# A change to a kernel

A Trainium2 kernel in raw Bass for eight cores. Each change is traced through the code before it is run; then its result is given, and at the end why.

## The inputs

From the reference program:

~~~python
kernel_name = 'mk_recurrent_d1_jaxref_r8_1c3831'
~~~

The reference program's inputs, by name, type and shape, before any split over the cores:

~~~text
L0_attn_x: float32 [32, 256, 128]
L0_attn_rel_pos: float32 [16, 256]
L0_attn_in_proj_w: float32 [384, 128]
L0_attn_in_proj_b: float32 [384]
L0_attn_out_w: float32 [128, 128]
L0_attn_out_b: float32 [128]
L0_attn_w1: float32 [512, 128]
L0_attn_b1: float32 [512]
L0_attn_w2: float32 [128, 512]
L0_attn_b2: float32 [128]
L0_attn_ln1_g: float32 [128]
L0_attn_ln1_b: float32 [128]
L0_attn_ln2_g: float32 [128]
L0_attn_ln2_b: float32 [128]
L0_ffn_W_r: float32 [128, 128]
L0_ffn_W_k: float32 [128, 128]
L0_ffn_W_v: float32 [128, 128]
L0_ffn_mu_r: float32 [128]
L0_ffn_mu_k: float32 [128]
~~~

## The kernel

This version passes the check below. Parts that the changes do not touch are left out, as marked.

~~~python
from contextlib import ExitStack
import numpy as np
import concourse.bass as bass
from concourse import mybir
CORES = 8
ALL_BATCHES, SEQ, EMB, HEADS = 32, 256, 128, 16
BATCHES = ALL_BATCHES // CORES
PAIRS = BATCHES // 2
LAST, LATE = BATCHES - 1, BATCHES - 2
HEAD_DIM = EMB // HEADS
TILE = 128
TT = SEQ // TILE
HIDDEN = 4 * EMB
FT = HIDDEN // TILE
EPS = 1e-5
BOTH_SCALE, BOTH_OFFSET = 1 + EPS, EPS * EPS
MASKED = -1e30
QSCALE = HEAD_DIM ** -0.5
HALF = HEADS // 2
GROUP = 4
ROWS = 32
GROUPS = HEADS // GROUP
ALL_GROUPS = BATCHES * GROUPS
WHOLE_GROUPS = LAST * GROUPS
SCORES = TILE + SEQ
UNITS = 3
PARTS = 6
PART_UNITS = 2
QUERY_ORDER = (1, 0)
SQUARE = 32
TURN_LAG = 1
VALUE_LAG = 2
THIRD_BY_VECTOR = (1, 4, 8, 11)
HELD = 4
WARM_PRODUCTS = 11
C_ID = 0
C_WQ = C_ID + EMB
C_WK_ATT = C_WQ + EMB
C_BQ = C_WK_ATT + EMB
C_BK = C_BQ + 1
# ... lines 41 to 44 left out
C_MR = C_L2 + 1
C_MK = C_MR + 1
C_BV = C_MK + 1
C_B1 = C_BV + 1
C_MASK = C_B1 + FT
C_MIX = C_MASK + GROUPS
C_WV_ATT = C_MIX
C_WR = C_WV_ATT + EMB
C_WK = C_WR + EMB
C_WV = C_WK + EMB
C_MLP = C_WV + EMB
C_WO = C_MLP
C_W1 = C_WO + EMB
C_W2 = C_W1 + HIDDEN
C_BO = C_W2 + HIDDEN
C_B2 = C_BO + EMB
C_ALL = C_B2 + EMB
F32 = mybir.dt.float32
BF16 = mybir.dt.bfloat16
ALU = mybir.AluOpType
ACT = mybir.ActivationFunctionType
def group_heads(grp):
    return [grp // 2 * HALF + 2 * j + grp % 2 for j in range(GROUP)]
def first_step(b):
    return (b + 1) * GROUPS - 1 + VALUE_LAG
def gated_block(nc, x, consts, rel_qk, out):
    with ExitStack() as ctx:
        def sb(name, shape, dt=F32):
            return ctx.enter_context(nc.sbuf_tensor(name, shape, dt))
        def sem(name):
            return ctx.enter_context(nc.semaphore(name))
# ... lines 76 to 87 left out
        negmean = sb("negmean", [128, BATCHES, TT])
        xn0 = sb("xn0", [128, BATCHES, TT, EMB])
        xh = sb("xh", [128, 2, TT, EMB])
        xn0T = sb("xn0T", [128, BATCHES, SEQ + 1])
        xn1T = sb("xn1T", [128, BATCHES, SEQ])
        vst = sb("vst", [128, BATCHES, TT, HEADS, 32])
# ... lines 94 to 125 left out
        bank = {name: ctx.enter_context(nc.psum_tensor(name, [128, 512], F32))
                for name in ("psS0", "psS1", "psS2", "psS3", "psB0", "psB1", "psP", "psQ")}
        s_x = [sem(f"s_xin{b}") for b in range(BATCHES)]
        s_cqk, s_cmix, s_cmlp = sem("s_cqk"), sem("s_cmix"), sem("s_cmlp")
        s_relA = [sem(f"s_relA{grp}") for grp in range(GROUPS)]
        s_bq, s_fill, s_vfill, s_idle = sem("s_bq"), sem("s_fill"), sem("s_vfill"), sem("s_idle")
        s_stats, s_mv, s_lna, s_rstd = sem("s_stats"), sem("s_mv"), sem("s_lna"), sem("s_rstd")
        s_negmean, s_xh = sem("s_negmean"), sem("s_xh")
        s_xn0 = [sem(f"s_xnorm{b}") for b in range(BATCHES)]
        s_xhps, s_xn0ps, s_xn1T, s_xn0T = sem("s_xhps"), sem("s_xn0ps"), sem("s_xn1T"), sem("s_xn0T")
        s_qps, s_kaps, s_q = sem("s_qps"), sem("s_kaps"), sem("s_q")
        s_kT, s_first, s_km = sem("s_kT"), sem("s_first"), sem("s_km")
# ... lines 138 to 163 left out
        def col(c):
            return cst[:, c:c + 1]
        def spread(c):
            return cst[:, c:c + EMB].unsqueeze(1).to_broadcast([128, TT, EMB])
        def thirds(g):
            by_vector = sum(done <= g for done in THIRD_BY_VECTOR)
            return (s_again2, by_vector) if g in THIRD_BY_VECTOR else (s_less2, g + 1 - by_vector)
        def chains(s):
            return [(b, s - first_step(b)) for b in range(LAST) if -2 <= s - first_step(b) <= 1]
        def part_tiles(m):
            if m < GROUPS:
                return [(m, 1, slice(0, SEQ))]
            first = 2 * (m - GROUPS)
            return [(first + w, 0, slice(w * TILE, (w + 1) * TILE)) for w in range(2)]
        def part_score(m):
            flat = score[:].rearrange("p a g s -> p (a g s)")
            size = GROUP * SEQ
            return flat[:, m % 3 * size:(m % 3 + 1) * size].rearrange("p (g s) -> p g s", g=GROUP)
        def part_prob(m, i):
            n = PART_UNITS * m + i
            return prob[:, n // UNITS, n % UNITS]
        def part_rel(grp, j, t):
            return relA[:, GROUP * grp + j, SEQ - (t + 1) * TILE:SEQ]
        def head_index(grp, j):
            return (WHOLE_GROUPS + grp) * GROUP + j
        XH_BANK = ["psB0", "psQ", "psP", "psP"]
        XN0_BANK = ["psP", "psQ", "psP", "psP"]
        QK_BANK = [None, "psQ", "psB1", "psB1"]
        V_BANK = ["psP", "psP"]
        MIX_K_BANK = ["psP", "psP"]
        MIX_R_BANK = ["psQ", "psB1"]
        MIX_Y_BANK = ["psQ", "psB1"]
        BIAS_BANK = "psQ"
        ATTEND_BANK = ["psP", "psQ", "psP"]
        MIDDLE_BANK = ["psP", "psP", "psP"]
        UP_BANK = [("psP", "psQ"), ("psP", "psQ"), ("psS1", "psS2")]
        DOWN_BANK = ["psP", "psP", "psP"]
        TILE_ATTEND_BANK = {1: "psS0", 0: "psS3"}
        TILE_MIDDLE_BANK = {1: "psS0", 0: "psQ"}
        TILE_UP_BANK = {1: ("psB0", "psB1"), 0: ("psS2", "psS0")}
        TILE_DOWN_BANK = {1: "psS1", 0: "psS3"}
        def q_source(b):
            return bank["psQ" if b == 0 else QK_BANK[b]][:, 0:SEQ]
        def k_source(b):
            return bank["psB1"][:, 0:SEQ] if b == 0 else bank[QK_BANK[b]][:, SEQ:2 * SEQ]
        block = ctx.enter_context(nc.Block())
        @block.sync
        def _(sp):
            xv = x.rearrange("b (t p) e -> b p t e", p=TILE)
            ov = out.rearrange("b (t p) e -> b p t e", p=TILE)
            def load_x(b):
                sp.dma_start(xin[:, b], xv[b]).then_inc(s_x[b], 16)
            def load_rel(grp):
                rows = slice(grp * GROUP, (grp + 1) * GROUP)
                sp.dma_start(relA[:, rows], rel_qk[:, rows]).then_inc(s_relA[grp], 16)
            def store_out(b):
                sp.wait_ge(s_yo[b], 1)
                sp.dma_start(ov[b], yo[:, b % 2]).then_inc(s_out[b], 16)
            def store_half(k, t):
                sp.wait_ge(s_halves, k + 1)
                sp.dma_start(ov[LAST, :, t], yo[:, LAST % 2, t]).then_inc(s_out[LAST], 16)
            load_x(0)
            sp.dma_start(cst[:, 0:C_MIX], consts[:, 0:C_MIX]).then_inc(s_cqk, 16)
            load_x(1)
            load_rel(0)
            load_x(2)
            load_x(3)
            sp.dma_start(cst[:, C_MIX:C_MLP], consts[:, C_MIX:C_MLP]).then_inc(s_cmix, 16)
            for grp in range(1, GROUPS):
                load_rel(grp)
            sp.dma_start(cst[:, C_MLP:C_ALL], consts[:, C_MLP:C_ALL]).then_inc(s_cmlp, 16)
            for b in range(LAST):
                store_out(b)
            for k, t in enumerate(QUERY_ORDER):
                store_half(k, t)
            for b in range(BATCHES):
                sp.wait_ge(s_out[b], 16 * TT if b == LAST else 16)
        @block.gpsimd
        def _(pool):
            def power(b0, b1, n):
                pool.wait_ge(s_lna, n)
                nc.gpsimd.tensor_tensor(rstd[:, :, b0:b1], lna[:, :, b0:b1], neghalf[:, :, b0:b1],
                                        ALU.pow).then_inc(s_rstd, 1)
            def norm0(b):
                pool.wait_ge(s_rstd, min(b + 2, 4))
                pool.wait_ge(s_negmean, min(b + 1, 3))
                for t in range(TT):
                    ins = nc.gpsimd.tensor_scalar(xn0[:, b, t], xin[:, b, t], negmean[:, b, t:t + 1],
                                                  rstd[:, 0, b, t:t + 1], ALU.add, ALU.mult)
                ins.then_inc(s_xn0[b], 1)
            def keys_apart(b):
                first = 0 if b else 1
                pool.wait_ge(s_kT, b + 1)
                shape = [128, GROUPS - first, SEQ]
                nc.gpsimd.tensor_tensor(kM[:, b, first:GROUPS], kT[:, b].unsqueeze(1).to_broadcast(shape),
                                        cst[:, C_MASK + first:C_MASK + GROUPS].unsqueeze(2).to_broadcast(shape),
                                        ALU.mult).then_inc(s_km, 1)
            def differences(p):
                pool.wait_ge(s_xn0T, 2 * p + 2)
                if p:
                    pool.wait_ge(s_xk, p)
                    pool.wait_ge(s_xr, p)
                both = slice(2 * p, 2 * p + 2)
                nc.gpsimd.tensor_tensor(dx[:], xn0T[:, both, 1:SEQ + 1], xn0T[:, both, 0:SEQ],
                                        ALU.subtract).then_inc(s_dx, 1)
            def square(p):
                pool.wait_ge(s_krelu, p + 1)
                nc.gpsimd.tensor_tensor(krelu[:], krelu[:], krelu[:], ALU.mult).then_inc(s_kact, 1)
            def less_max(g):
                pool.wait_ge(s_max, GROUP * g + 2)
                for t, keys in enumerate((slice(0, TILE), slice(TILE, SCORES))):
                    rows = score[:, g % 2, 0:2, keys]
                    top = negmax[:, GROUP * g:GROUP * g + 2, t].unsqueeze(2).to_broadcast(list(rows.shape))
                    ins = nc.gpsimd.tensor_tensor(rows, top, rows, ALU.subtract)
                ins.then_inc(s_less01, 1)
# ... lines 279 to 286 left out
            def tile_power(k, t):
                pool.wait_ge(s_tvar, k + 1)
                nc.gpsimd.tensor_tensor(lnb[:, 1, t:t + 1], lnb[:, 0, t:t + 1], neghalf[:, 0, 0, 0:1],
                                        ALU.pow).then_inc(s_tln, 1)
            def residual(b):
                pool.wait_ge(s_bo, 1)
                pool.wait_ge(s_xn0[b], 1)
                if b:
                    pool.wait_ge(s_x1, TT * b)
                bias = bo[:].unsqueeze(1).to_broadcast([128, TT, EMB])
                nc.gpsimd.tensor_tensor(xb[:], xn0[:, b], bias, ALU.add).then_inc(s_xb, 1)
            def power2(b):
                pool.wait_ge(s_var2, b + 1)
                nc.gpsimd.tensor_tensor(lnb[:, 1], lnb[:, 0], neghalf[:, 0, 0], ALU.pow).then_inc(s_ln2, 1)
            def norm2(b):
                nc.gpsimd.tensor_scalar(lnb[:, 2], mv2[:, :, 0], -1.0, 1.0, ALU.mult, ALU.mult).then_inc(s_mean2, 1)
                pool.wait_ge(s_ln2, b + 1)
                pool.wait_ge(s_mean2, b + 1)
                if b:
                    pool.wait_ge(s_x2Tps, b)
                for t in range(TT):
                    ins = nc.gpsimd.tensor_scalar(xh2[:, t], x1[:, b % 2, t], lnb[:, 2, t:t + 1],
                                                  lnb[:, 1, t:t + 1], ALU.add, ALU.mult)
                ins.then_inc(s_xh2, 1)
            def without_down(b):
                pool.wait_ge(s_cmlp, 16)
                if b < LAST:
                    pool.wait_ge(s_x1, TT * (b + 1))
                else:
                    pool.wait_ge(s_tx1, TT)
                nc.gpsimd.tensor_tensor(x1b[:], x1[:, b % 2], spread(C_B2), ALU.add).then_inc(s_x1b, 1)
# ... lines 318 to 323 left out
            def finish(b):
                pool.wait_ge(s_gy, b + 1)
                pool.wait_ge(s_base, b + 1)
                if b >= 2:
                    pool.wait_ge(s_out[b - 2], 16)
                nc.gpsimd.tensor_tensor(yo[:, b % 2], gy[:], base[:, b % 2], ALU.add).then_inc(s_yo[b], 1)
            nc.gpsimd.memset(neghalf[:], -0.5).then_inc(s_fill, 1)
            nc.gpsimd.memset(xn0T[:, :, 0:1], 0.0).then_inc(s_fill, 1)
            nc.gpsimd.memset(vst[:, 1:BATCHES], 0.0).then_inc(s_fill, 1)
            pool.wait_ge(s_fill, 3)
            pool.wait_ge(s_vfill, 1)
            for i in (1, 0):
                pool.wait_ge(s_lna, 1)
                nc.gpsimd.tensor_tensor(rstd[:, i, 0], lna[:, i, 0], neghalf[:, i, 0], ALU.pow).then_inc(s_rstd, 1)
            for gg in range(2):
                column = vst[:].rearrange("p s t (m g) w -> p (s t m) g w", g=2)[:, :, gg, 16 + 8 * gg:17 + 8 * gg]
                nc.gpsimd.memset(column, 1.0).then_inc(s_fill, 1)
            power(1, 2, 2)
            norm0(1)
            pool.wait_ge(s_cqk, 16)
            keys_apart(0)
            for s in range(WHOLE_GROUPS):
                if s in (6, 10):
                    keys_apart(s // GROUPS + 1)
                if s in (7, 11):
                    power2(s // GROUPS - 1)
                    norm2(s // GROUPS - 1)
                less_max(s)
                if s == 0:
                    power(2, BATCHES, 3)
                if s == 1:
                    norm0(2)
                    norm0(3)
                if s == 2:
                    differences(0)
                    keys_apart(1)
                if s == 5:
                    square(0)
                if s == 7:
                    differences(1)
                if s == 8:
                    without_down(0)
                if s == 11:
                    square(1)
                if s in (5, 9):
                    residual(s // GROUPS - 1)
            part_less_max(0)
            without_down(1)
            finish(0)
            part_less_max(1)
            residual(LATE)
            part_less_max(2)
            finish(1)
            part_less_max(3)
            power2(LATE)
            part_less_max(4)
            part_less_max(5)
            norm2(LATE)
            residual(LAST)
            without_down(LATE)
            for k, t in enumerate(QUERY_ORDER):
                tile_power(k, t)
            without_down(LAST)
            finish(LATE)
        @block.scalar
        def _(act):
            def turned(b):
                act.wait_ge(s_xhps, b + 1)
                if b:
                    act.wait_ge(s_xn0ps, b + 1)
                nc.scalar.activation(xn1T[:, b], bank[XH_BANK[b]][:, 0:SEQ], ACT.Identity, scale=col(C_G1),
                                     bias=col(C_L1)).then_inc(s_xn1T, 1)
            def turned0(b):
                act.wait_ge(s_fill, 2)
                act.wait_ge(s_xn0ps, b + 1)
                nc.scalar.activation(xn0T[:, b, 1:SEQ + 1], bank[XN0_BANK[b]][:, SEQ:2 * SEQ],
                                     ACT.Copy).then_inc(s_xn0T, 1)
            def queries(b):
                act.wait_ge(s_qps, b + 1)
                if b:
                    act.wait_ge(s_kaps, b + 1)
                nc.scalar.activation(qT[:, b], q_source(b), ACT.Identity, scale=QSCALE, bias=bqs[:]).then_inc(s_q, 1)
            def keys(b):
                nc.scalar.activation(kT[:, b], k_source(b), ACT.Identity, bias=col(C_BK)).then_inc(s_kT, 1)
            def values(p):
                act.wait_ge(s_vps, p + 1)
                dst = vst[:, 2 * p:2 * p + 2].rearrange("p s t h w -> p (s t h w)")
                dst = bass.AP(dst.tensor, dst.offset,
                              [list(dst.ap[0]), [64, 2 * TT * HEADS // 2], [32 + HEAD_DIM, 2], [1, HEAD_DIM]])
                nc.scalar.activation(dst, bank[V_BANK[p]][:].rearrange("p (m g w) -> p m g w", g=2, w=HEAD_DIM),
                                     ACT.Copy).then_inc(s_v, 1)
            def relu_k(p):
                act.wait_ge(s_kps, p + 1)
                if p:
                    act.wait_ge(s_yps, p)
                nc.scalar.activation(krelu[:], bank[MIX_K_BANK[p]][:], ACT.Relu, scale=0.5).then_inc(s_krelu, 1)
            def tanh_r(p):
                act.wait_ge(s_rps, p + 1)
                nc.scalar.activation(thr[:, p], bank[MIX_R_BANK[p]][:], ACT.Tanh, scale=0.5).then_inc(s_thr, 1)
            def tanh_y(p):
                act.wait_ge(s_y2, p + 1)
                if p:
                    act.wait_ge(s_gate, p)
                nc.scalar.activation(thy[:], thr[:, p], ACT.Tanh).then_inc(s_thy, 1)
            def less_max(g, j, done):
                n = GROUP * g + j
                act.wait_ge(s_max, n + 1)
                for t, keys in enumerate((slice(0, TILE), slice(TILE, SCORES))):
                    rows = score[:, g % 2, j, keys]
                    ins = nc.scalar.activation(rows, rows, ACT.Identity, scale=-1.0, bias=negmax[:, n, t:t + 1])
                ins.then_inc(done, 1)
            def exponentiate(g, i):
                act.wait_ge(s_turned, UNITS * g + i + 1)
                if g >= HELD:
                    act.wait_ge(s_pv, g // 2 - 1)
                nc.scalar.activation(prob[:, g % HELD, i], bank[f"psB{i % 2}"][:], ACT.Exp).then_inc(s_prob, 1)
            def take_middle(b):
                act.wait_ge(s_x2Tps, b + 1)
                if b:
                    act.wait_ge(s_upps, 2 * b)
                nc.scalar.activation(xmT[:], bank[MIDDLE_BANK[b]][:, 0:SEQ], ACT.Identity, scale=col(C_G2),
                                     bias=col(C_L2)).then_inc(s_xmT, 1)
# ... lines 446 to 454 left out
            def part_less_max(m, j):
                act.wait_ge(s_pmax, GROUP * m + j + 1)
                for grp, t, keys in part_tiles(m):
                    rows = part_score(m)[:, j, keys]
                    n = head_index(grp, j)
                    ins = nc.scalar.activation(rows, rows, ACT.Identity, scale=-1.0, bias=negmax[:, n, t:t + 1])
                ins.then_inc(s_pless23, 1)
            def part_exponentiate(m, i):
                act.wait_ge(s_pturned, PART_UNITS * m + i + 1)
                act.wait_ge(s_pv, (WHOLE_GROUPS - HELD + (PART_UNITS * m + i) // UNITS) // 2 + 1)
                nc.scalar.activation(part_prob(m, i), bank[f"psB{i}"][:], ACT.Exp).then_inc(s_pprob, 1)
            def tile_middle(k, t):
                act.wait_ge(s_upps, 2 * LAST)
                act.wait_ge(s_tmid, k + 1)
                nc.scalar.activation(xmT[:, t * TILE:(t + 1) * TILE], bank[TILE_MIDDLE_BANK[t]][:, 0:TILE], ACT.Identity,
                                     scale=col(C_G2), bias=col(C_L2)).then_inc(s_txmT, 1)
            def tile_hidden(k, t):
                act.wait_ge(s_dnps, LAST)
                act.wait_ge(s_tup, 2 * k + 1)
                for i in range(2):
                    ins = nc.scalar.activation(hT[:, i, t * TILE:(t + 1) * TILE],
                                               bank[TILE_UP_BANK[t][0]][:, i * TILE:(i + 1) * TILE], ACT.Relu,
                                               bias=col(C_B1 + i))
                ins.then_inc(s_th, 1)
            act.wait_ge(s_fill, 1)
            nc.scalar.activation(warm[:], neghalf[:, 0, 0, 0:1], ACT.Exp)
            act.wait_ge(s_cqk, 16)
            turned(0)
            act.wait_ge(s_bq, 1)
            queries(0)
            act.wait_ge(s_kaps, 1)
            act.wait_ge(s_first, 1)
            keys(0)
            for s in range(WHOLE_GROUPS):
                g = s - TURN_LAG
                if s == 0:
                    turned0(0)
                    turned(1)
                    turned0(1)
                if s == 4:
                    turned(3)
                    turned0(3)
                if s == 5:
                    tanh_r(0)
                if s == 6:
                    queries(2)
                    keys(2)
                if s == 8:
                    take_middle(0)
                if s == 9:
                    hidden(0, 1)
                if s == 10:
                    queries(3)
                    keys(3)
                if g >= 0:
                    exponentiate(g, 0)
                    if s == 10:
                        relu_k(1)
                    exponentiate(g, 1)
                if s == 1:
                    queries(1)
                    keys(1)
                if s == 8:
                    tanh_y(0)
                if s not in THIRD_BY_VECTOR:
                    less_max(s, 2, s_less2)
                if s == 1:
                    act.wait_ge(s_fill, 5)
                    values(0)
                if s == 4:
                    relu_k(0)
                if s == 8:
                    hidden(0, 0)
                if g >= 0 and s % 2 == 0:
                    exponentiate(g, 2)
                less_max(s, 3, s_less3)
                if s % 2 == 1:
                    exponentiate(g, 2)
                if s == 2:
                    turned(2)
                    turned0(2)
                if s == 5:
                    values(1)
            g = WHOLE_GROUPS - 1
            tanh_r(1)
            take_middle(1)
            exponentiate(g, 0)
            exponentiate(g, 1)
            part_less_max(0, 2)
            hidden(1, 0)
            exponentiate(g, 2)
            part_less_max(0, 3)
            hidden(1, 1)
            for m in range(1, PARTS - 1):
                part_exponentiate(m - 1, 0)
                part_exponentiate(m - 1, 1)
                part_less_max(m, 2)
                part_less_max(m, 3)
                if m == 1:
                    tanh_y(1)
# ... lines 555 to 568 left out
        def _(dve):
            def token_stats(b):
                dve.wait_ge(s_x[b], 16)
                for t in range(TT):
                    ins = nc.vector.bn_stats(stats[:, b, t], xin[:, b, t])
                ins.then_inc(s_stats, 1)
            def token_means(b):
                dve.wait_ge(s_stats, b + 1)
                for t in range(TT):
                    ins = nc.vector.bn_aggr(mv[:, b, t], stats[:, b, t])
                ins.then_inc(s_mv, 1)
            def norm_args(b0, b1):
                dve.wait_ge(s_mv, b1)
                v = mv[:, b0:b1, :, 1]
                nc.vector.tensor_scalar(lna[:, 1, b0:b1], v, BOTH_SCALE, BOTH_OFFSET, ALU.mult, ALU.add)
                nc.vector.tensor_scalar(lna[:, 0, b0:b1], v, EPS, None, ALU.add).then_inc(s_lna, 1)
                nc.vector.tensor_scalar(negmean[:, b0:b1], mv[:, b0:b1, :, 0], -1.0, None,
                                        ALU.mult).then_inc(s_negmean, 1)
            def norm1(b):
                if b >= 2:
                    dve.wait_ge(s_xhps, b - 1)
                for t in range(TT):
                    ins = nc.vector.tensor_scalar(xh[:, b % 2, t], xin[:, b, t], mv[:, b, t, 0:1],
                                                  rstd[:, 1, b, t:t + 1], ALU.subtract, ALU.mult)
                ins.then_inc(s_xh, 1)
            def first_keys(g0, g1):
                dve.wait_ge(s_kaps, 1)
                shape = [128, g1 - g0, SEQ]
                nc.vector.scalar_tensor_tensor(out=kM[:, 0, g0:g1], in0=k_source(0).unsqueeze(1).to_broadcast(shape),
                                               scalar=col(C_BK),
                                               in1=cst[:, C_MASK + g0:C_MASK + g1].unsqueeze(2).to_broadcast(shape),
                                               op0=ALU.add, op1=ALU.mult).then_inc(s_first, 1)
            def mix(p, dst, c, done, used):
                both = slice(2 * p, 2 * p + 2)
                dve.wait_ge(s_dx, p + 1)
                if p:
                    dve.wait_ge(used, p)
                nc.vector.scalar_tensor_tensor(out=dst[:], in0=dx[:], scalar=col(c), in1=xn0T[:, both, 0:SEQ],
                                               op0=ALU.mult, op1=ALU.add).then_inc(done, 1)
            def product(p):
                dve.wait_ge(s_yps, p + 1)
                dve.wait_ge(s_thr, p + 1)
                nc.vector.scalar_tensor_tensor(out=thr[:, p], in0=thr[:, p], scalar=1.0, in1=bank[MIX_Y_BANK[p]][:],
                                               op0=ALU.add, op1=ALU.mult).then_inc(s_y2, 1)
            def gates(p):
                dve.wait_ge(s_thy, p + 1)
                nc.vector.scalar_tensor_tensor(out=gate[:, 2 * p:2 * p + 2].rearrange("p b n -> p (b n)"), in0=thy[:],
                                               scalar=1.0, in1=thr[:, p], op0=ALU.add, op1=ALU.mult).then_inc(s_gate, 1)
            def row_max(n):
# ... lines 618 to 622 left out
                dve.wait_ge(s_sps, n + 1)
                for t, keys in enumerate((slice(0, TILE), slice(TILE, SCORES))):
                    ins = nc.vector.tensor_tensor_reduce(
                        out=score[:, g % 2, j, keys], in0=bank[f"psS{j}"][:, keys],
# ... lines 627 to 629 left out
            def less_max(g, j, done):
                n = GROUP * g + j
                dve.wait_ge(s_max, n + 1)
                for t, keys in enumerate((slice(0, TILE), slice(TILE, SCORES))):
                    ins = nc.vector.scalar_tensor_tensor(
                        out=score[:, g % 2, j, keys], in0=bank[f"psS{j}"][:, keys], scalar=negmax[:, n, t:t + 1],
                        in1=relA[:, n % HEADS, SEQ - (t + 1) * TILE:SEQ], op0=ALU.add, op1=ALU.add)
                ins.then_inc(done, 1)
            def turn_heads(b, u):
                dve.wait_ge(s_pv, 2 * b + u + 1)
                nc.vector.transpose(heads[:, u].rearrange("p n i g w -> p (n i g w)"),
                                    bank["psQ"][:, 0:SEQ]).then_inc(s_heads, 1)
            def normalise(b, u):
                dve.wait_ge(s_heads, 2 * b + u + 1)
                nc.vector.reciprocal(rsum[:, u], heads[:, u, :, 1, :, 0]).then_inc(s_rsum, 1)
                dve.wait_ge(s_rsum, 2 * b + u + 1)
                nc.vector.tensor_tensor(
                    on[:, :, u], heads[:, u, :, 0],
                    rsum[:, u].unsqueeze(3).to_broadcast([128, SEQ // SQUARE, 2, HEAD_DIM]), ALU.mult).then_inc(s_on, 1)
            def turn_back(b):
                dve.wait_ge(s_on, 2 * b + 2)
                if b:
                    dve.wait_ge(s_attps, b)
                nc.vector.transpose(onT[:], on[:].rearrange("p n u g w -> p (n u g w)")).then_inc(s_onT, 1)
            def add_biases():
                dve.wait_ge(s_bvps, 1)
                nc.vector.tensor_tensor(bo[:], bank[BIAS_BANK][:, 0:EMB], cst[:, C_BO:C_BO + EMB],
                                        ALU.add).then_inc(s_bo, 1)
            def middle_stats(b):
                dve.wait_ge(s_attps, b + 1)
                dve.wait_ge(s_xb, b + 1)
                if b >= 2:
                    dve.wait_ge(s_x1b, b - 1)
                for t in range(TT):
                    nc.vector.tensor_tensor(x1[:, b % 2, t], bank[ATTEND_BANK[b]][:, t * EMB:(t + 1) * EMB],
                                            xb[:, t], ALU.add).then_inc(s_x1, 1)
                for t in range(TT):
                    dve.wait_ge(s_x1, TT * b + t + 1)
                    nc.vector.bn_stats(stats2[:, t], x1[:, b % 2, t]).then_inc(s_st2, 1)
                if b:
                    dve.wait_ge(s_xh2, b)
                for t in range(TT):
                    dve.wait_ge(s_st2, TT * b + t + 1)
                    ins = nc.vector.bn_aggr(mv2[:, t], stats2[:, t])
                ins.then_inc(s_mv2, 1)
                dve.wait_ge(s_mv2, b + 1)
                nc.vector.tensor_scalar(lnb[:, 0], mv2[:, :, 1], EPS, None, ALU.add).then_inc(s_var2, 1)
# ... lines 677 to 698 left out
            def tile_heads(k, t):
                blocks = slice(t * TILE // SQUARE, (t + 1) * TILE // SQUARE)
                dve.wait_ge(s_tpv, 2 * k + 2)
                nc.vector.transpose(heads[:, k].rearrange("p n i g w -> p (n i g w)"),
                                    bank["psQ"][:, 0:SEQ]).then_inc(s_theads, 1)
                dve.wait_ge(s_theads, k + 1)
                nc.vector.reciprocal(rsum[:, k], heads[:, k, :, 1, :, 0]).then_inc(s_trsum, 1)
# ... lines 706 to 726 left out
            def tile_norm(k, t):
                dve.wait_ge(s_tln, k + 1)
                dve.wait_ge(s_x2Tps, LAST)
                nc.vector.tensor_scalar(xh2[:, t], x1[:, LAST % 2, t], mv2[:, t, 0:1], lnb[:, 1, t:t + 1],
                                        ALU.subtract, ALU.mult).then_inc(s_txh, 1)
# ... lines 732 to 748 left out
            def gate_down(b):
                dve.wait_ge(s_dnps, b + 1)
                dve.wait_ge(s_gate, b // 2 + 1)
                if b:
                    dve.wait_ge(s_yo[b - 1], 1)
                ps = bank[DOWN_BANK[b]]
                nc.vector.tensor_tensor(gy[:], ps[:, 0:SEQ].rearrange("p (t e) -> p t e", t=TT),
                                        gate[:, b].rearrange("p (t e) -> p t e", t=TT), ALU.mult).then_inc(s_gy, 1)
# ... lines 757 to 761 left out
            dve.wait_ge(s_rstd, 1)
            norm1(0)
            dve.wait_ge(s_cqk, 16)
            nc.vector.tensor_scalar(bqs[:], col(C_BQ), QSCALE, None, ALU.mult).then_inc(s_bq, 1)
# ... lines 766 to 769 left out
            for t in range(TT):
                ins = nc.vector.tensor_scalar(xn0[:, 0, t], xin[:, 0, t], mv[:, 0, t, 0:1], rstd[:, 0, 0, t:t + 1],
                                              ALU.subtract, ALU.mult)
            ins.then_inc(s_xn0[0], 1)
            first_keys(0, 1)
            dve.wait_ge(s_rstd, 3)
            norm1(1)
            for s in range(WHOLE_GROUPS):
                for j in range(GROUP):
                    row_max(s * GROUP + j)
                if s in THIRD_BY_VECTOR:
                    less_max(s, 2, s_again2)
                for b, at in chains(s):
                    if at == -2:
                        turn_heads(b, 0)
                        normalise(b, 0)
                    if at == 0:
                        turn_heads(b, 1)
                        normalise(b, 1)
                        turn_back(b)
                    if at == 1:
                        middle_stats(b)
                if s == 10:
                    gate_down(0)
                if s == 0:
                    for b in range(2, BATCHES):
                        token_stats(b)
                    for b in range(2, BATCHES):
                        token_means(b)
                    norm_args(2, BATCHES)
                if s == 1:
                    dve.wait_ge(s_rstd, 4)
                    norm1(2)
                if s == 2:
                    add_biases()
                    norm1(3)
                if s == 3:
                    mix(0, xkT, C_MK, s_xk, s_kps)
                    mix(0, xrT, C_MR, s_xr, s_rps)
                if s == 6:
                    product(0)
                if s == 8:
                    gates(0)
                    mix(1, xkT, C_MK, s_xk, s_kps)
                if s == 9:
                    mix(1, xrT, C_MR, s_xr, s_rps)
            for m in range(PARTS):
                for j in range(GROUP):
                    part_row_max(m, j)
                if m == 0:
                    product(1)
                if m == 1:
                    turn_heads(LATE, 1)
                    normalise(LATE, 1)
                    turn_back(LATE)
                    gate_down(1)
                if m == 2:
                    gates(1)
                if m == 3:
                    middle_stats(LATE)
            part_less_max(PARTS - 1, 3)
# ... lines 831 to 836 left out
            gate_down(LATE)
            for k, t in enumerate(QUERY_ORDER):
                tile_hidden(k, t)
            for k, t in enumerate(QUERY_ORDER):
                tile_out(k, t)
        @block.tensor
        def _(pe):
            released = {}
            def claim(name, *by):
                for done, value in released.get(name, ()):
                    pe.wait_ge(done, value)
                released[name] = by
                return bank[name]
            def turn(dst, src):
                return nc.tensor.transpose(dst, src, ident)
            def weights(c, n=EMB):
                return cst[:, c:c + n]
            def keep_warm(n):
                for _ in range(n):
                    nc.tensor.matmul(bank["psS3"][:], idle[:, 0:128], idle[:], start=True, stop=True)
            def turn_normed(b):
                if b:
                    ps = claim(XH_BANK[b], (s_xn1T, b + 1), (s_xn0T, b + 1))
                else:
                    ps = claim(XH_BANK[b], (s_xn1T, b + 1))
                pe.wait_ge(s_xh, b + 1)
                for t in range(TT):
                    ins = turn(ps[:, t * TILE:(t + 1) * TILE], xh[:, b % 2, t])
                ins.then_inc(s_xhps, 1)
            def turn_normed0(b):
                ps = bank[XN0_BANK[b]] if b else claim(XN0_BANK[b], (s_xn0T, 1))
                pe.wait_ge(s_xn0[b], 1)
                for t in range(TT):
                    ins = turn(ps[:, SEQ + t * TILE:SEQ + (t + 1) * TILE], xn0[:, b, t])
                ins.then_inc(s_xn0ps, 1)
            def project_qk(b):
                if b == 0:
                    claim("psQ", (s_q, 1))
                    claim("psB1", (s_first, 1), (s_kT, 1))
                else:
                    claim(QK_BANK[b], (s_q, b + 1), (s_kT, b + 1))
                pe.wait_ge(s_xn1T, b + 1)
                nc.tensor.matmul(k_source(b), weights(C_WK_ATT), xn1T[:, b], start=True, stop=True).then_inc(s_kaps, 1)
                nc.tensor.matmul(q_source(b), weights(C_WQ), xn1T[:, b], start=True, stop=True).then_inc(s_qps, 1)
            def project_v(p):
                ps = claim(V_BANK[p], (s_v, p + 1))
                pe.wait_ge(s_cmix, 16)
                pe.wait_ge(s_xn1T, 2 * p + 2)
                for n in range(2 * TT):
                    b, t = 2 * p + n // TT, n % TT
                    ins = nc.tensor.matmul(ps[:, n * EMB:(n + 1) * EMB], xn1T[:, b, t * TILE:(t + 1) * TILE],
                                           weights(C_WV_ATT), start=True, stop=True)
                ins.then_inc(s_vps, 1)
            def mix_k(p):
                ps = claim(MIX_K_BANK[p], (s_krelu, p + 1))
                pe.wait_ge(s_xk, p + 1)
                nc.tensor.matmul(ps[:], weights(C_WK), xkT[:], start=True, stop=True).then_inc(s_kps, 1)
            def mix_r(p):
                ps = claim(MIX_R_BANK[p], (s_thr, p + 1))
                pe.wait_ge(s_xr, p + 1)
                for n in range(2 * TT):
                    ins = nc.tensor.matmul(ps[:, n * EMB:(n + 1) * EMB],
                                           xrT[:, n // TT, n % TT * TILE:(n % TT + 1) * TILE], weights(C_WR),
                                           start=True, stop=True)
                ins.then_inc(s_rps, 1)
            def mix_y(p):
                ps = claim(MIX_Y_BANK[p], (s_y2, p + 1))
                pe.wait_ge(s_kact, p + 1)
                for n in range(2 * TT):
                    ins = nc.tensor.matmul(ps[:, n * EMB:(n + 1) * EMB], krelu[:, n * TILE:(n + 1) * TILE],
                                           weights(C_WV), start=True, stop=True)
                ins.then_inc(s_yps, 1)
            def scores(g):
# ... lines 910 to 918 left out
                for j in range(GROUP):
                    rows = slice(ROWS * j, ROWS * (j + 1))
                    if j == 2 and g in THIRD_BY_VECTOR:
                        ps = claim("psS2", thirds(g))
                    else:
                        ps = claim(f"psS{j}", (s_max, GROUP * g + j + 1))
                    nc.tensor.matmul(ps[:, 0:TILE], qT[rows, b, 0:TILE], kM[rows, b, grp, 0:TILE], start=True, stop=True)
                for j in range(GROUP):
                    rows = slice(ROWS * j, ROWS * (j + 1))
                    nc.tensor.matmul(bank[f"psS{j}"][:, TILE:SCORES], qT[rows, b, TILE:SEQ], kM[rows, b, grp, :],
                                     start=True, stop=True).then_inc(s_sps, 1)
            def turn_scores(g, i):
                ps = claim(f"psB{i % 2}", (s_prob, UNITS * g + i + 1))
                if i == 0:
                    pe.wait_ge(s_less01, g + 1)
                if i == 1:
                    for done, value in (thirds(g), (s_less3, g + 1)):
                        pe.wait_ge(done, value)
                for n in range(GROUP):
                    if i == 2:
                        rows = score[:, g % 2, n, SEQ:SCORES]
                    else:
                        rows = score[:, g % 2, 2 * i + n // 2, n % 2 * TILE:(n % 2 + 1) * TILE]
                    ins = turn(ps[:, n * TILE:(n + 1) * TILE], rows)
                ins.then_inc(s_turned, 1)
            def weigh_values(p):
                b, u = p // 2, p % 2
                ps = claim("psQ", (s_heads, p + 1))
                if u == 0:
                    pe.wait_ge(s_v, b // 2 + 1)
                for gg in range(2):
                    g = 2 * p + gg
                    pe.wait_ge(s_prob, UNITS * (g + 1))
                    for kt in range(TT):
                        for j in range(GROUP):
                            w = vst[:, b, kt, group_heads(g % GROUPS)[j], :]
                            if kt == 0:
                                o = ps[ROWS * j:ROWS * (j + 1), 0:SEQ]
                                pr = prob[:, g % HELD, j // 2, (j % 2) * SEQ:(j % 2 + 1) * SEQ]
                            else:
                                o = ps[ROWS * j:ROWS * (j + 1), TILE:SEQ]
                                pr = prob[:, g % HELD, 2, j * TILE:(j + 1) * TILE]
                            ins = nc.tensor.matmul(o, w, pr, start=(gg == 0 and kt == 0),
                                                   stop=(gg == 1 and kt == 1), skip_group_check=True)
                ins.then_inc(s_pv, 1)
            def weigh_bias():
                ps = claim(BIAS_BANK, (s_bo, 1))
                pe.wait_ge(s_cmlp, 16)
                nc.tensor.matmul(ps[:, 0:EMB], col(C_BV).to_broadcast([128, TILE]), weights(C_WO), start=True,
                                 stop=True).then_inc(s_bvps, 1)
            def attend(b):
                ps = claim(ATTEND_BANK[b], (s_x1, TT * (b + 1)))
                pe.wait_ge(s_onT, b + 1)
                pe.wait_ge(s_cmlp, 16)
# ... lines 973 to 976 left out
            def turn_middle(b):
                ps = claim(MIDDLE_BANK[b], (s_xmT, b + 1))
                pe.wait_ge(s_xh2, b + 1)
                for t in range(TT):
                    ins = turn(ps[:, t * TILE:(t + 1) * TILE], xh2[:, t])
                ins.then_inc(s_x2Tps, 1)
            def up(b, i):
                ps = claim(UP_BANK[b][i], (s_h, 2 * b + i + 1))
                pe.wait_ge(s_xmT, b + 1)
                for j in range(2):
                    ins = nc.tensor.matmul(ps[:, j * SEQ:(j + 1) * SEQ], weights(C_W1 + (2 * i + j) * TILE), xmT[:],
                                           start=True, stop=True)
                ins.then_inc(s_upps, 1)
            def down_half(b, t):
                ps = claim(DOWN_BANK[b], (s_gy, b + 1)) if t == 0 else bank[DOWN_BANK[b]]
                for k in range(FT):
                    if k % 2 == 0:
# ... lines 994 to 998 left out
            def part_scores(m):
# ... lines 1000 to 1002 left out
                for grp, t, cols in part_tiles(m):
                    for j in range(GROUP):
                        rows = slice(ROWS * j, ROWS * (j + 1))
                        if cols.start == 0 and m == PARTS - 1 and j == 3:
                            ps = claim("psS3", (s_pagain3, 1))
                        elif cols.start == 0:
                            ps = claim(f"psS{j}", (s_pmax, GROUP * m + j + 1))
                        else:
                            ps = bank[f"psS{j}"]
                        ins = nc.tensor.matmul(ps[:, cols], qT[rows, LAST, t * TILE:(t + 1) * TILE],
# ... lines 1013 to 1015 left out
            def turn_part(m, i):
                ps = claim(f"psB{i}", (s_pprob, PART_UNITS * m + i + 1))
                if i == 0:
                    pe.wait_ge(s_pless01, m + 1)
                elif m < PARTS - 1:
                    pe.wait_ge(s_pless23, 2 * m + 2)
                else:
                    pe.wait_ge(s_pless23, 2 * m + 1)
                    pe.wait_ge(s_pagain3, 1)
                for n in range(GROUP):
                    ins = turn(ps[:, n * TILE:(n + 1) * TILE],
                               part_score(m)[:, 2 * i + n // 2, n % 2 * TILE:(n % 2 + 1) * TILE])
                ins.then_inc(s_pturned, 1)
            def weigh_tile(k, t, u):
                ps = claim("psQ", (s_theads, k + 1)) if u == 0 else bank["psQ"]
                pe.wait_ge(s_v, PAIRS)
                for gg in range(2):
                    m, first = (2 * u + gg, 0) if t else (GROUPS + u, gg * TILE)
                    pe.wait_ge(s_pprob, PART_UNITS * (m + 1))
                    for kt in range(t + 1):
# ... lines 1036 to 1043 left out
            def tile_attend(k, t):
                ps = claim(TILE_ATTEND_BANK[t], (s_tx1, k + 1))
                pe.wait_ge(s_tonT, k + 1)
                nc.tensor.matmul(ps[:, 0:EMB], onT[:, t * TILE:(t + 1) * TILE], weights(C_WO), start=True,
                                 stop=True).then_inc(s_tatt, 1)
            def tile_turn(k, t):
                ps = claim(TILE_MIDDLE_BANK[t], (s_txmT, k + 1))
                pe.wait_ge(s_txh, k + 1)
                turn(ps[:, 0:TILE], xh2[:, t]).then_inc(s_tmid, 1)
            def tile_up(k, t):
                for i in range(2):
                    ps = claim(TILE_UP_BANK[t][i], (s_hv if i else s_th, k + 1))
                    pe.wait_ge(s_txmT, k + 1)
                    for j in range(2):
# ... lines 1058 to 1060 left out
            def tile_down(k, t):
                ps = claim(TILE_DOWN_BANK[t], (s_tgy, k + 1))
                for i in range(FT):
                    if i == 0:
                        pe.wait_ge(s_th, k + 1)
                    if i == 2:
                        pe.wait_ge(s_hv, k + 1)
                    ins = nc.tensor.matmul(ps[:, 0:EMB], hT[:, i, t * TILE:(t + 1) * TILE], weights(C_W2 + i * EMB),
                                           start=(i == 0), stop=(i == FT - 1))
                ins.then_inc(s_tdown, 1)
            pe.wait_ge(s_idle, 1)
            keep_warm(WARM_PRODUCTS)
            pe.wait_ge(s_cqk, 16)
            turn_normed(0)
            project_qk(0)
            for s in range(WHOLE_GROUPS):
                scores(s)
                if s >= TURN_LAG:
                    turn_scores(s - TURN_LAG, 0)
                    turn_scores(s - TURN_LAG, 1)
                if s % 2 == 1 and s >= 3:
                    weigh_values((s - 3) // 2)
                    turn_scores(s - TURN_LAG, 2)
                if s == 0:
                    turn_normed0(0)
                    turn_normed(1)
                    turn_normed0(1)
                    project_qk(1)
                if s == 1:
                    project_v(0)
                if s in (2, 3):
                    turn_normed(s)
                    turn_normed0(s)
                if s == 4:
                    mix_k(0)
                if s == 5:
                    project_v(1)
                if s in (6, 10):
                    attend(s // GROUPS - 1)
                if s in (7, 11):
                    turn_middle(s // GROUPS - 1)
                if s == 8:
                    up(0, 0)
                if s == 9:
                    mix_k(1)
                if s == 1 or s % 2 == 0 and s:
                    turn_scores(s - TURN_LAG, 2)
                if s == 2:
                    weigh_bias()
                if s == 4:
                    mix_r(0)
                if s == 5:
                    project_qk(2)
                if s == 6:
                    mix_y(0)
                if s == 8:
                    up(0, 1)
                if s == 9:
                    project_qk(3)
                if s == 10:
                    down_half(0, 0)
                    down_half(0, 1)
                if s == 11:
                    mix_r(1)
            g = WHOLE_GROUPS - 1
            part_scores(0)
            turn_scores(g, 0)
            turn_scores(g, 1)
            up(1, 0)
            turn_scores(g, 2)
            up(1, 1)
            mix_y(1)
            for m in range(1, PARTS):
# ... lines 1134 to 1163 left out
def kernel(**inputs):
# ... lines 1165 to 1167 left out
    def t(w):
        return np.ascontiguousarray(w.T)
    def row(v):
        return np.tile(v[None, :], (128, 1))
    def column(v):
        return v[:, None]
    by_tile = np.array([group_heads(grp) for grp in range(GROUPS)])
    order = (by_tile.T[:, :, None] * HEAD_DIM + np.arange(HEAD_DIM)).reshape(-1)
    mask = (np.arange(EMB)[:, None] // HEAD_DIM % GROUPS == np.arange(GROUPS)[None, :]).astype(np.float32)
    w_q, w_k, w_v = a["L0_attn_in_proj_w"].reshape(3, EMB, EMB)
    b_q, b_k, b_v = a["L0_attn_in_proj_b"].reshape(3, EMB)
    turned = np.arange(EMB).reshape(2, GROUP, 2, HEAD_DIM).transpose(1, 0, 2, 3).reshape(-1)
    w2 = t(a["L0_attn_w2"]).reshape(FT, TILE, EMB).transpose(1, 0, 2).reshape(TILE, HIDDEN)
    consts = np.ascontiguousarray(np.concatenate([
        np.eye(128, dtype=np.float32), t(w_q[order]), t(w_k[order]), column(b_q[order]), column(b_k[order]),
        column(a["L0_attn_ln1_g"]), column(a["L0_attn_ln1_b"]), column(a["L0_attn_ln2_g"]),
        column(a["L0_attn_ln2_b"]), column(a["L0_ffn_mu_r"]), column(a["L0_ffn_mu_k"]), column(b_v[turned]),
        t(a["L0_attn_b1"].reshape(FT, TILE)), mask,
        t(w_v), t(a["L0_ffn_W_r"]), t(a["L0_ffn_W_k"]), t(a["L0_ffn_W_v"]),
        t(a["L0_attn_out_w"])[turned], t(a["L0_attn_w1"]), w2, row(a["L0_attn_out_b"]), row(a["L0_attn_b2"])], axis=1))
    rel = np.concatenate([np.full((HEADS, TILE), MASKED, np.float32), a["L0_attn_rel_pos"][:, :SEQ]], axis=1)
    i, j = np.arange(TILE)[:, None], np.arange(SEQ)[None, :]
# ... lines 1190 to 1193 left out
    args = [nc.dram_tensor("in_x", (BATCHES, SEQ, EMB), F32, kind="ExternalInput").ap()]
    args += [nc.dram_tensor(name, v.shape, F32, kind="ExternalInput").ap() for name, v in shared.items()]
    args.append(nc.dram_tensor("out_0", (BATCHES, SEQ, EMB), F32, kind="ExternalOutput").ap())
    gated_block(nc, *args)
    r = _run(nc, [{"in_x": x[c * BATCHES:(c + 1) * BATCHES], **shared} for c in range(CORES)],
             core_ids=list(range(CORES)))
    return np.concatenate([r.results[c]["out_0"] for c in range(CORES)], axis=0)
~~~

## The check

Each version is built for the chip and then run in the instruction-level simulator with its race detector on. The run must end, and the outputs must be finite and agree with the reference within bounds. A version can fail by a data race, a semaphore race, a deadlock, NaN or inf, wrong values, a read of memory that it has not written, or a refusal by the build. The simulator fills memory that was never written with NaN and refuses most reads of bytes that still belong to an earlier tile. The race detector takes semaphore waits and drains, with what follows from them, as order. Queue order serves between TensorE's matmuls and transposes, except in the row-tile case below; on another engine it does not order a compute instruction's write after an earlier compute instruction's read, whatever the distance. It also counts as data races, when nothing orders them, two engines on one PSUM bank and 32-partition quadrant, reads included; two matmuls from different row tiles of one tiling mode into one bank and quadrant; and two Pool instructions in which different Q7 cores both read or both write the same 16 partitions, the cores being counted from each operand's start partition. A wait on an engine's compute instruction covers its earlier compute instructions. Most reads of SBUF or PSUM bytes last written under another tensor's name are refused, padding included.

## Change 1, to the kernel above

~~~diff
--- before.py
+++ after.py
@@ -187,7 +187,7 @@
         def head_index(grp, j):
             return (WHOLE_GROUPS + grp) * GROUP + j
         XH_BANK = ["psB0", "psQ", "psP", "psP"]
-        XN0_BANK = ["psP", "psQ", "psP", "psP"]
+        XN0_BANK = ["psP", "psP", "psP", "psP"]
         QK_BANK = [None, "psQ", "psB1", "psB1"]
         V_BANK = ["psP", "psP"]
         MIX_K_BANK = ["psP", "psP"]
@@ -202,6 +202,8 @@
         TILE_MIDDLE_BANK = {1: "psS0", 0: "psQ"}
         TILE_UP_BANK = {1: ("psB0", "psB1"), 0: ("psS2", "psS0")}
         TILE_DOWN_BANK = {1: "psS1", 0: "psS3"}
+        def xn0_cols(b):
+            return slice(0, SEQ) if b == 1 else slice(SEQ, 2 * SEQ)
         def q_source(b):
             return bank["psQ" if b == 0 else QK_BANK[b]][:, 0:SEQ]
         def k_source(b):
@@ -350,12 +352,13 @@
                     norm2(s // GROUPS - 1)
                 less_max(s)
                 if s == 0:
+                    differences(0)
+                if s == 1:
                     power(2, BATCHES, 3)
-                if s == 1:
+                if s == 2:
                     norm0(2)
                     norm0(3)
-                if s == 2:
-                    differences(0)
+                if s == 3:
                     keys_apart(1)
                 if s == 5:
                     square(0)
@@ -389,14 +392,14 @@
         def _(act):
             def turned(b):
                 act.wait_ge(s_xhps, b + 1)
-                if b:
+                if b >= 2:
                     act.wait_ge(s_xn0ps, b + 1)
                 nc.scalar.activation(xn1T[:, b], bank[XH_BANK[b]][:, 0:SEQ], ACT.Identity, scale=col(C_G1),
                                      bias=col(C_L1)).then_inc(s_xn1T, 1)
             def turned0(b):
                 act.wait_ge(s_fill, 2)
                 act.wait_ge(s_xn0ps, b + 1)
-                nc.scalar.activation(xn0T[:, b, 1:SEQ + 1], bank[XN0_BANK[b]][:, SEQ:2 * SEQ],
+                nc.scalar.activation(xn0T[:, b, 1:SEQ + 1], bank[XN0_BANK[b]][:, xn0_cols(b)],
                                      ACT.Copy).then_inc(s_xn0T, 1)
             def queries(b):
                 act.wait_ge(s_qps, b + 1)
@@ -488,13 +491,12 @@
             for s in range(WHOLE_GROUPS):
                 g = s - TURN_LAG
                 if s == 0:
+                    turned(1)
                     turned0(0)
-                    turned(1)
                     turned0(1)
-                if s == 4:
+                if s == 5:
                     turned(3)
                     turned0(3)
-                if s == 5:
                     tanh_r(0)
                 if s == 6:
                     queries(2)
@@ -530,7 +532,7 @@
                 less_max(s, 3, s_less3)
                 if s % 2 == 1:
                     exponentiate(g, 2)
-                if s == 2:
+                if s == 3:
                     turned(2)
                     turned0(2)
                 if s == 5:
@@ -791,21 +793,20 @@
                         middle_stats(b)
                 if s == 10:
                     gate_down(0)
-                if s == 0:
+                if s == 1:
                     for b in range(2, BATCHES):
                         token_stats(b)
                     for b in range(2, BATCHES):
                         token_means(b)
                     norm_args(2, BATCHES)
-                if s == 1:
+                if s == 2:
                     dve.wait_ge(s_rstd, 4)
                     norm1(2)
-                if s == 2:
-                    add_biases()
-                    norm1(3)
                 if s == 3:
                     mix(0, xkT, C_MK, s_xk, s_kps)
+                    norm1(3)
                     mix(0, xrT, C_MR, s_xr, s_rps)
+                    add_biases()
                 if s == 6:
                     product(0)
                 if s == 8:
@@ -855,7 +856,7 @@
                 for _ in range(n):
                     nc.tensor.matmul(bank["psS3"][:], idle[:, 0:128], idle[:], start=True, stop=True)
             def turn_normed(b):
-                if b:
+                if b >= 2:
                     ps = claim(XH_BANK[b], (s_xn1T, b + 1), (s_xn0T, b + 1))
                 else:
                     ps = claim(XH_BANK[b], (s_xn1T, b + 1))
@@ -864,10 +865,10 @@
                     ins = turn(ps[:, t * TILE:(t + 1) * TILE], xh[:, b % 2, t])
                 ins.then_inc(s_xhps, 1)
             def turn_normed0(b):
-                ps = bank[XN0_BANK[b]] if b else claim(XN0_BANK[b], (s_xn0T, 1))
+                ps = bank[XN0_BANK[b]] if b else claim(XN0_BANK[b], (s_xn0T, 2))
                 pe.wait_ge(s_xn0[b], 1)
                 for t in range(TT):
-                    ins = turn(ps[:, SEQ + t * TILE:SEQ + (t + 1) * TILE], xn0[:, b, t])
+                    ins = turn(ps[:, xn0_cols(b)][:, t * TILE:(t + 1) * TILE], xn0[:, b, t])
                 ins.then_inc(s_xn0ps, 1)
             def project_qk(b):
                 if b == 0:
@@ -1082,15 +1083,12 @@
                     weigh_values((s - 3) // 2)
                     turn_scores(s - TURN_LAG, 2)
                 if s == 0:
+                    turn_normed(1)
                     turn_normed0(0)
-                    turn_normed(1)
                     turn_normed0(1)
                     project_qk(1)
                 if s == 1:
                     project_v(0)
-                if s in (2, 3):
-                    turn_normed(s)
-                    turn_normed0(s)
                 if s == 4:
                     mix_k(0)
                 if s == 5:
@@ -1105,10 +1103,13 @@
                     mix_k(1)
                 if s == 1 or s % 2 == 0 and s:
                     turn_scores(s - TURN_LAG, 2)
-                if s == 2:
+                if s == 3:
                     weigh_bias()
                 if s == 4:
                     mix_r(0)
+                if s in (3, 4):
+                    turn_normed(s - 1)
+                    turn_normed0(s - 1)
                 if s == 5:
                     project_qk(2)
                 if s == 6:
~~~

### Trace

1. Hunks in order.
- `XN0_BANK[1]` goes from psQ to psP.
- New `xn0_cols(b)`: 0:256 for b = 1, otherwise 256:512.
- Pool: `differences(0)` moves to s = 0, `power(2, BATCHES, 3)` to s = 1, `norm0(2)` and `norm0(3)` to s = 2, `keys_apart(1)` to s = 3.
- Scalar: `turned(1)` loses its wait on s_xn0ps; `turned0` reads `xn0_cols(b)`.
- Scalar order: `turned(1)`, `turned0(0)`, `turned0(1)` at s = 0; batch 3 turned at s = 5, batch 2 at the end of s = 3.
- Vector: statistics of batches 2 and 3 move to s = 1, `norm1(2)` to s = 2, `norm1(3)` and `add_biases` to s = 3.
- Tensor: `turn_normed(1)` releases psQ by s_xn1T alone; `turn_normed0(0)` releases psP by (s_xn0T, 2); writes use `xn0_cols`.
- Tensor order: `turn_normed(1)` before `turn_normed0(0)`; batches 2 and 3 turned at s = 3 and 4; `weigh_bias` at s = 3.

2. Bounds of the new columns. For b = 1, `ps[:, xn0_cols(b)][:, t * TILE:(t + 1) * TILE]` gives 0:128 and 128:256; for the others 256:384 and 384:512. The scalar read takes the same 256 columns, and `xn0T[:, b, 1:SEQ + 1]` holds 256. Each is within the 512-column bank, fp32, and legal for the TensorE write and the ScalarE read. Bytes are therefore written under the same name before each read.

3. psQ at s = 0. `project_qk(0)` released it by (s_q, 1). `turn_normed(1)` claims it, waits for that, and writes 0:256. `turned(1)` waits `s_xhps >= 2` and reads psQ. Does the dropped s_xn0ps wait leave a conflict there? The next writer of psQ is `project_qk(1)`, whose claim waits `s_xn1T >= 2`, met only by `turned(1)`. Since `turn_normed0(1)` no longer writes psQ, the dropped wait is not needed in that bank.

4. psP at s = 0. The tensor queue runs, in order:
- `turn_normed0(0)`: claim of psP with nothing earlier to wait for, then `pe.wait_ge(s_xn0[b], 1)`, writes 256:512, s_xn0ps becomes 1.
- `turn_normed0(1)`: `ps = bank[XN0_BANK[b]] if b else ...` makes no claim; only `s_xn0[1] >= 1` is awaited; writes 0:256, s_xn0ps becomes 2.

The scalar queue runs `turned(1)`, then `turned0(0)`, which waits `act.wait_ge(s_xn0ps, b + 1)`, that is 1, and reads psP 256:512. Then `turned0(1)` waits for 2.

So is the read by `turned0(0)` ordered with the write by `turn_normed0(1)`? The columns are disjoint, but both touch all four quadrants of the one bank psP. By the Trainium skill's PSUM page, a collision goes by bank and 32-partition quadrant, not by address, and a TensorE write with a ScalarE read at disjoint columns is among the colliding pairs.

5. Looking for a hidden order in either direction.
- Write before read: the scalar engine would need s_xn0ps at 2 before `turned0(0)`. Its earlier waits at s = 0 are s_fill 2, s_xn0ps 1, and in `turned(1)` s_xhps 2. s_xhps reaches 2 in `turn_normed(1)`, which stands ahead of both `turn_normed0` calls on the tensor queue. None covers `turn_normed0(1)`.
- Read before write: the tensor engine would need s_xn0T at 1. Between `turn_normed0(0)` and the write it waits only on `s_xn0[1]`. That comes from Pool's `norm0(1)`, run before the loop after `power(1, 2, 2)`, with waits on s_rstd 3 and s_negmean 2. Those lead back to the vector statistics and Pool itself, not to `turned0(0)`.

Hence nothing orders the two. The release value (s_xn0T, 2) protects only the next claimant of psP, `project_v(0)`. The old code had batch 1 in psQ, where `turned(1)` waited for s_xn0ps 2 for this very kind of pair.

6. Might timing hide it? `xn0[1]` can be ready before or after the scalar read, but the race detector takes order from waits, not from times. A lucky schedule does not create an order.

7. Remaining moves: Pool. `differences(0)` at s = 0 waits `s_xn0T >= 2`. The scalar queue gives that at the head of its s = 0, before its own `less_max(0, 3, ...)`, and those turns depend on PE work behind `scores(0)`. No cycle shows. `power` at s = 1 needs s_lna 3, given by vector `norm_args(2, BATCHES)` at s = 1 after its row maxima. `norm0(2)` at s = 2 needs s_rstd 4, reached by that `power`. `norm1(2)` at vector s = 2 needs the same 4.

8. psQ and psP at s = 3. `weigh_values(0)` claims psQ and waits `s_prob >= 6`; the scalar engine issued exponentials for g = 1 in its s = 2. `weigh_bias` claims psQ and waits `s_heads >= 1`; `chains(3)` gives at = 3 − 5 = −2 for b = 0, so `turn_heads(0, 0)` runs in vector s = 3 ahead of `add_biases`, which waits s_bvps 1. The order is consistent. `turn_normed(2)` claims psP after (s_v, 1) and needs s_xh 3 from `norm1(2)`.

9. psP at s = 4 and 5. `mix_k(0)` claims psP with s_xn1T 3 and s_xn0T 3, given by the scalar end of s = 3, and needs s_xk 1. `turn_normed(3)` then claims it after s_krelu 1, from `relu_k(0)` in scalar s = 4. `turned(3)` at scalar s = 5 needs s_xhps 4 and s_xn0ps 4; `project_v(1)` at s = 5 waits for its results. `mix_r(0)` claims psQ after s_bo 1, before `weigh_values(1)` waits s_thr 1. These close without a deadlock. For batches 2 and 3 `turned` still waits for s_xn0ps b + 1, so their shared bank is read after both transposes.

10. The xh slots: `norm1(2)` waits s_xhps 1 and `norm1(3)` waits s_xhps 2, matching the two-slot reuse. Lines of `row_max` and `scores` are partly left out; the finding does not rest on them.

11. Weighing: one fault stands, at s = 0, on every schedule as far as order by waits goes: the scalar read of psP in `turned0(0)` against the tensor write of psP in `turn_normed0(1)`, same bank and quadrants. The moves elsewhere close. The forecast is a reported data race through a PSUM bank conflict, met before any wrong value could be compared.

Verdict before the run: it fails with a data race (chance of passing: 4 in 100).

### Result

The version failed with a data race.

~~~text
PsumBankConflict: PSUM bank conflict (core 0): Activation READ(psP) and the earlier PE WRITE(psP) both use PSUM bank 6, partitions 0-31, and nothing orders them: the earlier instruction is PE instruction #29 and engine Activation is only synchronized with PE instructions through #27.
Prior Instruction I-1155 :  PE Matmult out=[dt.float32@psP_set+128:[[512, 128], [1, 128]]] in=[dt.float32@cst_set:[[2321, 128], [1, 128]], dt.float32@xn0_set+384:[[1024, 128], [1, 128]]] start_tensor_calc=True stop_tensor_calc=True is_transpose=True tile_size=(128, 128) tile_position=(0, 0)  update:S[s_xn0ps]++1
Current Instruction I-276 : ACT Activation wait:S[s_xn0ps]>=1 out=[dt.float32@xn0T_set+1:[[1028, 128], [1, 256]]] in=[dt.float32@psP_set+256:[[512, 128], [1, 256]], 0, 1, 0] func=ActivationFunctionType.Copy  update:S[s_xn0T]++1
~~~

## Trying a fix

Steps 4 and 5 found this: `turned0(0)` (I-276) waits only for `s_xn0ps` 1, while I-1155 is the second transpose of `turn_normed0(1)` in psP, bank 6. The scalar read needs count 2; its engine is synchronized only through PE #27, short of #29.

~~~diff
--- before.py
+++ after.py
@@ -399,5 +399,5 @@
             def turned0(b):
                 act.wait_ge(s_fill, 2)
-                act.wait_ge(s_xn0ps, b + 1)
+                act.wait_ge(s_xn0ps, max(b + 1, 2))
                 nc.scalar.activation(xn0T[:, b, 1:SEQ + 1], bank[XN0_BANK[b]][:, xn0_cols(b)],
                                      ACT.Copy).then_inc(s_xn0T, 1)
~~~

Both transposes into psP now precede `turned0(0)`, and `project_v(0)` still waits for both reads by `s_xn0T` 2. The second transpose needs `s_xn0[1]`, made by Pool before its loop, so no cycle arises; `turned(1)` already ran and frees psQ. Batches 2 and 3 keep their thresholds. The remaining risk is a second fault in the moved work of steps 3 to 5 or in left-out lines, though the printed claims and waits close. Chance of passing: 90 in 100.

The patched version passed the check.

The run confirms that `max(b + 1, 2)` orders the pair and that the moved work passes as a whole; the patched version was not run on a chip. The patch cures the fault. It gives up the overlap of `turned0(0)` with the transposes of `turn_normed0(1)`. A wait for `s_xn0T` at 1 in `turn_normed0(1)` would order them the other way; no run tested that, nor any moved hunk alone.

## Why change 1 failed

The rule comes from the check's text, and the PSUM page of the Trainium skill agrees: two engines on one bank and 32-partition quadrant need an order, even at disjoint columns.

Before the change, batch 1's transpose went to psQ, and `turned(1)` waited for `s_xn0ps` at 2 before it read that bank.

A chip would be harmed whenever the two overlap: the PSUM page measures `PSUM_COLLISION` and mostly wrong read data (this kernel: not run).

The trace in hindsight. The forecast before the run was right, by the real cause. Steps 4 and 5 decided it, and they hold.

Step 6's doubt about timing is settled: the detector reported the pair though the write had come earlier. The later moves closed in steps 7 to 10 stand in the patched version too, and it passed the check. Step 10 set aside the left-out lines of `row_max` and `scores`; the finding needed none of them.

To carry over. When a change moves an access into a PSUM bank that another engine also uses, check that waits or a drain order every pair of accesses by the two engines to the same 32-partition quadrant of that bank, reads included, in one direction or the other, even where the columns are disjoint.
